# A change to a kernel

A Trainium2 kernel in raw Bass. Each change is traced through the code before it is run; then its result is given, and at the end why.

## The inputs

The reference program's inputs, by name, type and shape:

~~~text
L0_attn_x: float32 [8, 1024, 128]
L0_attn_q_w: float32 [128, 128]
L0_attn_k_w: float32 [128, 128]
L0_attn_v_w: float32 [128, 128]
L0_attn_out_w: float32 [128, 128]
L0_attn_out_b: float32 [128]
L0_ffn_w1_w: float32 [512, 128]
L0_ffn_w1_s: float32 [512]
L0_ffn_w2_w: float32 [512, 128]
L0_ffn_w2_s: float32 [512]
L0_ffn_h1_w: float32 [512, 512]
L0_ffn_h1_s: float32 [512]
L0_ffn_h2_w: float32 [512, 512]
L0_ffn_h2_s: float32 [512]
L0_ffn_w3_w: float32 [128, 512]
L0_ffn_w3_s: float32 [128]
L1_attn_qk: float32 [128, 128]
L1_attn_ov: float32 [128, 128]
L1_ffn_ln_gamma: float32 [128]
L1_ffn_ln_beta: float32 [128]
L1_ffn_mu: float32 [128, 16, 16]
L1_ffn_scale: float32 [1]
L1_ffn_w1: float32 [16, 128, 32]
L1_ffn_b1: float32 [16, 32]
L1_ffn_w2: float32 [16, 32, 128]
L1_ffn_b2: float32 [16, 128]
~~~

## The kernel

This version passes the check below. Parts that the changes do not touch are left out, as marked.

~~~python
from contextlib import ExitStack
import concourse.bass as bass
from concourse import mybir
F32 = mybir.dt.float32
BF16 = mybir.dt.bfloat16
ALU = mybir.AluOpType
ACT = mybir.ActivationFunctionType
AX_X = mybir.AxisListType.X
P = 128
B = 8
S = 1024
D = 128
NT = S // P
TT = B * NT
CH = 512
NB = 3
HID = 512
MC = HID // P
H = 16
HD = D // H
G = 4
NG = H // G
KBLK = 64
NKB = S // KBLK
ROWS = NB * NB * HD
AROWS = 96
BROWS = AROWS + NB
UNITS = 2 * NG
SCALE0 = float(HD) ** -0.5
LN_EPS = 1e-5
def wait(eng, sem, value):
    if not (isinstance(value, int) and value <= 0):
        eng.wait_ge(sem, value)
def make_identity(nc, ctx, ident, ident16, ident_done):
    block = ctx.enter_context(nc.Block())
    @block.gpsimd
    def _(pool):
        pool.memset(ident[:, :], 0.0).then_inc(ident_done, 1)
        pool.wait_ge(ident_done, 1)
        pool.affine_select(out=ident[:, :], in_=ident[:, :], compare_op=ALU.not_equal, fill=1.0, base=0,
                           pattern=[[-1, P]], channel_multiplier=1).then_inc(ident_done, 1)
        pool.wait_ge(ident_done, 2)
        pool.tensor_copy(ident16[:, :], ident[:, :]).then_inc(ident_done, 1)
def load_stacks(sp, b, g, q_scr, k_scr, q_st, k_st, stack_loaded):
    heads = slice(g * G, (g + 1) * G)
    for r in range(NB):
        rows = slice(r * NB * HD, (r + 1) * NB * HD)
        sp.dma_start(q_st[g][rows, :, :], q_scr[b, heads, :, :].rearrange("h r t -> r h t")).then_inc(stack_loaded[g], 16)
        sp.dma_start(k_st[g][rows, :, :],
                     k_scr[b, heads, r * HD:(r + NB) * HD, :].rearrange("h r t -> r h t")).then_inc(stack_loaded[g], 16)
def project_qkv(nc, xT, wqT, wkT, wvT, q_scr, k_scr, v_scr, q_st, k_st, stack_loaded):
    with ExitStack() as ctx:
        def sb(name, shape, dt):
            return ctx.enter_context(nc.sbuf_tensor(name, shape, dt))
        def sem(name):
            return ctx.enter_context(nc.semaphore(name))
        def two(name):
            return [sem(f"{name}{c}") for c in range(2)]
        w = [sb(f"w_{n}", [P, D], F32) for n in "qkv"]
        xt = sb("xt", [P, 2, CH], F32)
        parts = sb("parts", [P, 2, 2, NB, S], BF16)
# ... lines 62 to 75 stand in the diff
                body(0, par)
            with eng.Fori(1, B // 2) as pair:
                for par in range(2):
                    body(pair, par)
        @block.sync
        def _(sp):
            for t, src in zip(w, (wqT, wkT, wvT)):
                sp.dma_start(t[:, :], src).then_inc(w_loaded, 16)
            for c in range(2):
                sp.dma_start(xt[:, c, :], xT[:, c * CH:(c + 1) * CH]).then_inc(x_loaded[c], 16)
            def store(pair, par):
                b = pair * 2 + par
                for o, scr in enumerate((q_scr, k_scr)):
                    for c in range(2):
                        sp.wait_ge(part3[c], b * 2 + (o + 1))
                    for i in range(NB if o == 0 else NB + 2):
                        sp.dma_start(scr[b, :, i * HD:(i + 1) * HD, :],
                                     parts[:, par, o, i % NB, :]).then_inc(qk_written[par], 16)
                for c in range(2):
                    sp.wait_ge(v_copied[c], b + 1)
# ... lines 96 to 102 stand in the diff
            with sp.Fori(1, B // 2) as pair:
                for par in range(2):
                    store(pair, par)
            for par in range(2):
                sp.wait_ge(qk_written[par], B // 2 * QK_DMAS * 16)
                sp.wait_ge(v_written[par], B // 2 * 16)
        @block.gpsimd
        def _(pool):
            def batch(pair, par):
                b = pair * 2 + par
                for c in range(2):
                    for o in range(2):
                        pool.wait_ge(part2[c], b * 2 + (o + 1))
                        pool.tensor_tensor(parts[:, par, o, 2, c * CH:(c + 1) * CH], rest[:, c, o, :],
# ... lines 117 to 126 stand in the diff
                    for o in range(2):
                        wait(dve, part3[c], b * 2)
# ... lines 129 to 145 stand in the diff
                wait(act, v_written[par], pair * 16)
                for c in range(2):
                    cols = slice(c * CH, (c + 1) * CH)
                    for o in range(2):
                        act.wait_ge(projected[c], b * 3 + (o + 1))
                        act.activation(parts[:, par, o, 0, cols], proj[c][o][:, :], ACT.Copy).then_inc(part1[c], 1)
                    act.wait_ge(projected[c], b * 3 + 3)
                    act.activation(v_sb[:, par, c * 4:c * 4 + 4, :].rearrange("p a b -> p (a b)"), proj[c][2][:, :],
# ... lines 154 to 159 stand in the diff
            for par in range(2):
                batch(0, par)
            with act.Fori(1, B // 2 - 1) as pair:
                for par in range(2):
# ... lines 164 to 170 stand in the diff
            def batch(pair, par):
                b = pair * 2 + par
                for c in range(2):
                    pe.wait_ge(x_loaded[c], b * 16 + 16)
                    for o in range(2):
                        wait(pe, rested[c], b * 2)
                        pe.matmul(proj[c][o][:, :], w[o][:, :], xt[:, c, :], start=True,
                                  stop=True).then_inc(projected[c], 1)
                    wait(pe, v_copied[c], b)
                    for j in range(CH // P):
                        mm = pe.matmul(proj[c][2][:, j * D:(j + 1) * D], xt[:, c, j * P:(j + 1) * P], w[2][:, :],
                                       start=True, stop=True)
                    mm.then_inc(projected[c], 1)
            each_batch(pe, batch)
def head_attention(nc, ident, ident16, q_scr, k_scr, v_scr, nm_scr, q_st, k_st, stack_loaded, o_raw, m_first, m_all, loads):
    with ExitStack() as ctx:
        def sb(name, shape, dt):
            return ctx.enter_context(nc.sbuf_tensor(name, shape, dt))
        def sem(name):
            return ctx.enter_context(nc.semaphore(name))
        QT = CH // P
        v_in = sb("v_in", [P, NT, D], F32)
        v_pad = [sb(f"v_pad{i}", [P, NT, G, 32], F32) for i in range(2)]
        prob = sb("prob", [P, 2, G, CH], F32)
        blk_max = sb("blk_max", [P, 2, G * QT, NKB], F32)
        first_max = sb("first_max", [P, G * QT], F32)
        row_max = sb("row_max", [P, G * QT], F32)
        neg_max = sb("neg_max", [P, G * QT], F32)
        neg_rest = sb("neg_rest", [P, G * QT], F32)
        neg_parts = sb("neg_parts", [P, P // (G * QT), G * QT], BF16)
        negT = sb("negT", [NB * G * QT, P], BF16)
        zeros = sb("zeros", [P, NT, G, HD], F32)
        minus = sb("minus", [P, G * QT], F32)
        oT = sb("oT", [P, CH], F32)
        psum = [ctx.enter_context(nc.psum_tensor(f"bank{i}", [P, CH], F32)) for i in range(4)]
        max_ps = [ctx.enter_context(nc.psum_tensor(f"max_ps{i}", [P, 2 * CH], F32)) for i in range(2)]
        ring, acc = psum[0:3], psum[3]
        ring16 = [r[:, :].bitcast(BF16) for r in ring]
        TURNS = []
        for t in range(NT):
            TURNS += [("s", t * G + h) for h in range(G)]
            TURNS += {2: [("o", 0)], 4: [("n", 0)], 5: [None], 7: [None]}.get(t, [])
        assert len(TURNS) % len(ring) == 0
        def bank_of(turn):
            return TURNS.index(turn) % len(ring)
        def wait_bank(pe, turn, unit, no_neg):
            k = TURNS.index(turn) - len(ring)
            while TURNS[k] is None or (TURNS[k][0] == "n" and k >= 0 and no_neg):
                k -= len(ring)
            kind, n = TURNS[k]
            at = unit if k >= 0 else unit - 1
            if kind == "s":
                wait(pe, exp_done, at * (NT * G) + (n + 1))
            elif kind == "o":
                wait(pe, o_kept, at)
            else:
                wait(pe, neg_copied, at + 2)
        pads_set = sem("pads_set")
        v_loaded, v_padded = sem("v_loaded"), sem("v_padded")
        max_scored, max_taken = sem("max_scored"), sem("max_taken")
        max_done, neg_done = sem("max_done"), sem("neg_done")
        chain = sem("neg_chain")
        neg_turned, neg_copied, neg_written, bias_loaded = sem("neg_turned"), sem("neg_copied"), sem("neg_written"), sem("bias_loaded")
        scored, exp_done, pv_done = sem("scored"), sem("exp_done"), sem("pv_done")
        acc_copied, o_turned, o_kept = sem("acc_copied"), sem("o_turned"), sem("o_kept")
        block = ctx.enter_context(nc.Block())
        def each_batch(eng, body):
            body(0, True, False)
            with eng.Fori(1, B - 1) as b:
                body(b, False, False)
            body(B - 1, False, True)
        @block.sync
        def _(sp):
            def load_bias(unit, u):
                g, half = u % UNITS // 2, u % 2
                sp.wait_ge(neg_copied, unit + 1)
                sp.dma_start(nm_scr[half, :, :], negT[:, :]).then_inc(neg_written, 16)
                sp.wait_ge(neg_written, unit * 16 + 16)
                sp.dma_start(q_st[g][AROWS:BROWS, :, half * CH:(half + 1) * CH],
                             nm_scr[half, :, :].rearrange("(i h q) p -> i h (q p)", i=NB, h=G)
                             ).then_inc(bias_loaded, 16)
            sp.dma_start(v_in[:, :, :], v_scr[0, :, :, :]).then_inc(v_loaded, 16)
            load_bias(0, 0)
            def batch(b, first, last):
                for u in range(UNITS):
                    g = u // 2
                    if u % 2 == 0 and not (last and g >= 2):
                        wait(sp, pv_done, b * (UNITS * NT) + (u - 2) * NT)
                        load_stacks(sp, b + (g + 2) // NG, (g + 2) % NG, q_scr, k_scr, q_st, k_st, stack_loaded)
                    if u == 6 and not last:
                        wait(sp, v_padded, b * NG + NG)
                        sp.dma_start(v_in[:, :, :], v_scr[b + 1, :, :, :]).then_inc(v_loaded, 16)
                    if not (last and u == UNITS - 1):
                        load_bias(b * UNITS + (u + 1), u + 1)
            each_batch(sp, batch)
# ... lines 266 to 318 left out
        def _(dve):
# ... lines 320 to 352 left out
            copy_acc(B * UNITS - 1)
        @block.scalar
        def _(act):
# ... lines 356 to 361 left out
            def copy_neg(unit):
                act.wait_ge(neg_turned, unit + 1)
                wait(act, neg_written, unit * 16)
                act.activation(negT[:, :], ring16[bank_of(("n", 0))][0:NB * G * QT, 0:P], ACT.Copy).then_inc(neg_copied, 1)
# ... lines 366 to 383 left out
            keep_output(B * UNITS - 1, (B - 1) * NT + QT, UNITS - 1)
        @block.tensor
        def _(pe):
            def max_pair(b, unit, u, s):
                g, half, h, qt = u % UNITS // 2, u % 2, s // QT, s % QT
                if s == 0 and half == 0:
                    pe.wait_ge(stack_loaded[g], b * (2 * NB * 16) + 2 * NB * 16)
                wait(pe, max_taken, unit * (G * QT) + (s - 1))
                q0 = half * CH + qt * P
                for k in range(2):
                    mm = pe.matmul(max_ps[s % 2][:, k * CH:(k + 1) * CH], q_st[g][0:AROWS, h, q0:q0 + P],
                                   k_st[g][0:AROWS, h, k * CH:(k + 1) * CH], start=True, stop=True)
                mm.then_inc(max_scored, 1)
            def score_tile(b, u, t, h, last):
# ... lines 398 to 400 left out
                pe.matmul(ring[bank_of(turn)][:, :], k_st[g][0:BROWS, h, t * P:(t + 1) * P],
                          q_st[g][0:BROWS, h, half * CH:(half + 1) * CH], start=True, stop=True).then_inc(scored, 1)
# ... lines 403 to 451 left out
            values(B - 1, B * UNITS - 1, UNITS - 1, NT - 1)
            pe.wait_ge(exp_done, B * UNITS * NT * G)
            turn_output(B * UNITS - 1)
# ... lines 455 to 474 left out
QT = CH // P
# ... lines 476 to 493 left out
def gated_mlp(nc, ident, t, W, o_raw, recip, X):
    with ExitStack() as ctx:
        def sb(name, shape, dt=F32):
            return ctx.enter_context(nc.sbuf_tensor(name, shape, dt))
        def sem(name):
            return ctx.enter_context(nc.semaphore(name))
# ... lines 500 to 504 left out
        oT, x1T = sb("oT_c", [P, CH]), sb("x1T", [P, CH])
        silu = sb("silu", [P, 2, CH])
        gated, hid1, hid2 = (sb(n, [P, MC, CH]) for n in ("gated", "hid1", "hid2"))
        post = sb("post", [P, QT, D])
        const = {n: sb(f"c_{n}", [P, QT]) for n in ("eps", "half")}
        ln = {k: dict(stats=sb(f"stats_{k}", [P, QT, 6]), moments=sb(f"moments_{k}", [P, QT + 1, 2]),
                      var=sb(f"var_{k}", [P, QT]), rstd=sb(f"rstd_{k}", [P, QT]),
                      sems={n: sem(f"{k}_{n}") for n in ("stats", "moments", "var", "rstd", "used")})
              for k in ("front", "back")}
        ring = [ctx.enter_context(nc.psum_tensor(f"ring{i}", [P, CH], F32)) for i in range(4)]
        turn, proj, down = (ctx.enter_context(nc.psum_tensor(n, [P, CH], F32)) for n in ("turn_c", "proj_c", "down_c"))
        const_set = sem("const_set")
        x_loaded = [sem(f"x_in_loaded{i}") for i in range(2)]
        xb_done, oc_done, o_turned, oT_done, projected = (sem(n) for n in ("xb_done", "oc_done", "o_turned2", "oT_done", "projected2"))
        pre_done, x1_done, x1_turned, x1T_done = (sem(n) for n in ("pre_done", "x1_done", "x1_turned", "x1T_done"))
        ab_done, silu_done, gated_done, hid_done, gelu_done = (sem(n) for n in ("ab_done", "silu_done", "gated_done", "hid_done", "gelu_done"))
        down_done, scaled, post_done, x2_done = (sem(n) for n in ("down_done", "scaled", "post_done", "x2_done"))
        block = ctx.enter_context(nc.Block())
        N = B * 2
        def each_pair(eng, body):
            body(0, True, False)
            with eng.Fori(1, B - 1) as b:
                body(b, False, False)
            body(B - 1, False, True)
        @block.sync
        def _(sp):
            def load_x(c, par):
                wait(sp, xb_done, c - 1)
                sp.dma_start(x_in[par][:, :, :],
# ... lines 534 to 541 left out
            each_pair(sp, pair)
        @block.gpsimd
        def _(pool):
# ... lines 545 to 550 left out
            def add_bias(c, par, b):
                pool.wait_ge(x_loaded[par], b * 16 + 16)
                wait(pool, pre_done, c)
                pool.tensor_tensor(xb[:, :, :], x_in[par][:, :, :],
                                   bias[:, :].unsqueeze(1).to_broadcast([P, QT, D]), ALU.add).then_inc(xb_done, 1)
# ... lines 556 to 569 left out
        def _(dve):
            def divide(c):
                wait(dve, o_turned, c)
                dve.tensor_tensor(oc[:, :, :].rearrange("p t (h d) -> p (t h) d", d=HD),
                                  o_raw[:, bass.ds(c * QT, QT), :, 0:HD].rearrange("p t h d -> p (t h) d"),
                                  recip[:, bass.ds(c * (QT * H), QT * H)].unsqueeze(2).to_broadcast([P, QT * H, HD]),
# ... lines 576 to 598 left out
            def back(c, par):
                dve.wait_ge(down_done, c + 1)
                wait(dve, x2_done, c)
                dve.tensor_tensor(post[:, :, :], down[:, :].rearrange("p (t d) -> p t d", d=D),
                                  s3[:, :].unsqueeze(1).to_broadcast([P, QT, D]), ALU.mult).then_inc(scaled, 1)
# ... lines 604 to 742 left out
def causal_attention(nc, ident, W, X):
    with ExitStack() as ctx:
        def sb(name, shape, dt=F32):
            return ctx.enter_context(nc.sbuf_tensor(name, shape, dt))
        def sem(name):
            return ctx.enter_context(nc.semaphore(name))
        def ps(name, cols=CH):
            return ctx.enter_context(nc.psum_tensor(name, [P, cols], F32))
# ... lines 751 to 755 left out
        xT = [sb(f"xT{i}", [P, S]) for i in range(2)]
        yT = [sb(f"yT{i}", [P, S]) for i in range(2)]
        xov = [sb(f"xov{i}", [P, NT, D]) for i in range(2)]
        prob = [sb(f"prob_d{i}", [P, S]) for i in range(2)]
# ... lines 760 to 765 left out
        sems = {n: sem(f"d_{n}") for n in ("stats", "moments", "var", "rstd", "used")}
        score = [ps(f"score{i}", 2 * CH) for i in range(2)]
        turned, piece, outp = [ps(f"turned{i}") for i in range(2)], ps("piece"), ps("outp")
        const_set, mask_set = sem("const_set_d"), sem("mask_set")
        xs_done, made, copied = sem("xs_done"), sem("piece_made"), sem("piece_copied")
        scored, masked, topped, negged, exp_done = (sem(n) for n in ("scored_d", "masked", "topped", "negged", "exp_done_d"))
        turn_done, turn_copied, pv_done, inv_done, pre_done, x_done = (sem(n) for n in ("turn_done", "turn_copied", "pv_done_d", "inv_done", "pre_done_d", "x_done"))
# ... lines 773 to 775 left out
        def each_pair(eng, body):
            body(0, True, False)
            with eng.Fori(1, B // 2 - 1) as b:
                body(b, False, False)
            body(B // 2 - 1, False, True)
# ... lines 781 to 825 left out
        def _(dve):
# ... lines 827 to 836 left out
            def copy_piece(bb, f, par):
# ... lines 838 to 843 left out
                dst = (xT[par][:, h * CH:(h + 1) * CH], yT[par][:, h * CH:(h + 1) * CH],
# ... lines 845 to 888 left out
            residual(B - 1, NT - 1, 1)
            finish(B * 2 - 1)
        @block.tensor
        def _(pe):
            def make_piece(bb, f, par):
# ... lines 894 to 897 left out
                if f // 2 == 1:
                    mm = pe.matmul(piece[:, :], qk[:, :], xT[par][:, h * CH:(h + 1) * CH], start=True, stop=True)
# ... lines 900 to 908 left out
            def scores(bb, i, par):
# ... lines 910 to 912 left out
                for k in range(i // QT + 1):
                    w = min(CH, (i + 1) * P - k * CH)
                    mm = pe.matmul(score[i % 2][:, k * CH:k * CH + w], yT[par][:, i * P:(i + 1) * P],
                                   xT[par][:, k * CH:k * CH + w], start=True, stop=True)
# ... lines 917 to 954 left out
            values(B - 1, NT - 1, 1)
def soft_experts(nc, ident, W, X, out):
    with ExitStack() as ctx:
        def sb(name, shape, dt=F32):
            return ctx.enter_context(nc.sbuf_tensor(name, shape, dt))
        def sem(name):
            return ctx.enter_context(nc.semaphore(name))
        def ps(name, cols=CH):
            return ctx.enter_context(nc.psum_tensor(name, [P, cols], F32))
# ... lines 964 to 979 left out
        xuT, comb = sb("xuT", [P, S]), sb("comb", [P, NT, SL])
        row_top, row_neg = sb("row_top_e", [P, NT]), sb("row_neg_e", [P, NT])
        row_sum, row_inv = [sb(f"row_sum{i}", [P, NT]) for i in range(2)], [sb(f"row_inv{i}", [P, NT]) for i in range(2)]
        combT = [sb(f"combT{i}", [P, 2, S]) for i in range(2)]
        dispT, disp = sb("dispT", [P, 2, S]), sb("disp", [P, NT, SL])
# ... lines 985 to 989 left out
        ring, colp = [ps(f"ring_e{i}") for i in range(2)], ps("colp", 2 * CH)
        slot_hid, so_ps, out_ps = ps("slot_hid"), ps("so_ps"), ps("out_ps", 2 * CH)
        slot_ps, hid_ps = slot_hid[:, 0:SL], slot_hid[:, SL:2 * SL]
        fs = {n: sem(f"f_{n}") for n in ("stats", "moments", "var", "rstd", "used")}
        ls = {n: sem(f"l_{n}") for n in ("stats", "moments", "var", "rstd", "used")}
        const_set, mu_step, own_set = sem("const_set_e"), sem("mu_step"), sem("own_set")
        xm_done, xg_done, xn_done, sq_done, sumsq_done, guard_done, inorm_done, xu_done = (sem(n) for n in (
            "xm_done", "xg_done", "xn_done", "sq_done", "sumsq_done", "guard_done", "inorm_done", "xu_done"))
        ring_ready, ring_free = [sem(f"ring_ready{i}") for i in range(2)], [sem(f"ring_free{i}") for i in range(2)]
        row_topped, row_negged, row_exp, row_inved = sem("row_topped"), sem("row_negged"), sem("row_exp"), sem("row_inved")
        col_scored, col_topped, col_negged, col_exp, col_inved, disp_normed = (sem(n) for n in (
            "col_scored", "col_topped", "col_negged", "col_exp", "col_inved", "disp_normed"))
        slotted, slot_copied, hidden_done, gelu_done, owned, so_done, so_added = (sem(n) for n in (
            "slotted", "slot_copied", "hidden_done", "gelu_done_e", "owned", "so_done", "so_added"))
        combined, added, fin_done, stored = sem("combined"), sem("added"), sem("fin_done"), [sem(f"stored{i}") for i in range(2)]
# ... lines 1005 to 1008 left out
        def task(name, b):
            tasks, before = (FRONT, 0) if b is None else (BACK if isinstance(b, int) and b == B - 1 else BOTH, None)
# ... lines 1011 to 1014 left out
        def each_pair(eng, body):
            body(0, True, False)
            with eng.Fori(1, B // 2 - 1) as b:
                body(b, False, False)
            body(B // 2 - 1, False, True)
# ... lines 1020 to 1025 left out
        def _(sp):
            def step(b, par, first, last, last_pair):
                sp.wait_ge(fin_done, b + 1)
                sp.dma_start(out.rearrange("b (t p) d -> p (b t) d", p=P)[:, bass.ds(b * NT, NT), :],
                             fin[par][:, :, :]).then_inc(stored[par], 16)
            steps(sp, step)
            for i in range(2):
                sp.wait_ge(stored[i], B // 2 * 16)
        @block.gpsimd
        def _(pool):
# ... lines 1036 to 1040 left out
            def wide(v):
                return v[:, :].unsqueeze(1).to_broadcast([P, NT, D])
# ... lines 1043 to 1073 left out
            norm_rstd(pool, l_moments, l_var, l_rstd, eps, half, ls, B - 1, NT)
        @block.vector
        def _(dve):
# ... lines 1077 to 1096 left out
            def unit(b, par, before):
                dve.wait_ge(inorm_done, b + 1)
                wait(dve, ring_ready[1], before)
                dve.tensor_tensor(xu[:, :, :], xn[par][:, :, :], inv_norm[:, :].unsqueeze(2).to_broadcast([P, NT, D]),
# ... lines 1101 to 1206 left out
            add_combined(B - 1, 1)
            output_stats(B - 1)
            output(B - 1, 1)
        @block.scalar
        def _(act):
# ... lines 1212 to 1230 left out
            def copy_x(s):
                for q in range(2):
# ... lines 1233 to 1235 left out
                    act.activation(xuT[:, q * CH:(q + 1) * CH], ring[i][:, :], ACT.Copy).then_inc(ring_free[i], 1)
# ... lines 1237 to 1244 left out
            def comb_dst(par):
                return lambda q: combT[par][:, q // 2, (q % 2) * CH:(q % 2 + 1) * CH]
# ... lines 1247 to 1280 left out
        def _(pe):
# ... lines 1282 to 1308 left out
            def col_logits(b, h):
                wait(pe, col_exp, b * 2 + h)
                for k in range(2):
                    mm = pe.matmul(colp[:, k * CH:(k + 1) * CH], mu_unit[:, h * P:(h + 1) * P], xuT[:, k * CH:(k + 1) * CH],
# ... lines 1313 to 1390 left out
def weight_tiles(nc, ctx, t, loaded):
# ... lines 1392 to 1394 left out
    def tile(name, shape, src, part=None):
        if name not in W:
            W[name] = ctx.enter_context(nc.sbuf_tensor(f"w_{name}", shape, F32))
        dst = W[name][tuple(slice(None) for _ in shape)] if part is None else W[name][:, part, :]
# ... lines 1399 to 1407 left out
    for name, src in (("bias", "out_b"), ("s3", "s3"), ("gamma", "gamma"), ("beta", "beta")):
        tile(name, [P, D], row(src).to_broadcast([P, D]))
    tile("mscale", [P, 1], row("mscale").to_broadcast([P, 1]))
# ... lines 1411 to 1416 left out
    for half in range(2):
        tile("eb2", [P, 2, D], t["eb2"][half * 8:half * 8 + 8, :].unsqueeze(1).to_broadcast([8, 16, D]), half)
    return W, loads
def build(nc, t, out):
    def dram(name, shape, dt):
        return nc.dram_tensor(name, shape, dt, kind="Internal").ap()
    q_scr = dram("q_scr", (B, H, NB * HD, S), BF16)
    k_scr = dram("k_scr", (B, H, (NB + 2) * HD, S), BF16)
    v_scr = dram("v_scr", (B, P, NT, D), F32)
    nm_scr = dram("nm_scr", (2, NB * G * QT, P), BF16)
    with ExitStack() as top:
        def sb(ctx, name, shape, dt=F32):
            return ctx.enter_context(nc.sbuf_tensor(name, shape, dt))
# ... lines 1430 to 1435 left out
        with ExitStack() as ctx:
            o_raw = sb(ctx, "o_raw", [P, TT, H, HD + 1])
            recip = sb(ctx, "recip", [P, TT * H])
            with ExitStack() as inner:
                in_x = X[:, :, :].rearrange("p t d -> p (t d)").bitcast(BF16).rearrange("p (g h s) -> p g h s", g=NG, h=G)
                q_st = [in_x[:, g, :, :] for g in range(NG)]
                k_st = [sb(inner, f"k_stack{g}", [P, G, S], BF16) for g in range(NG)]
                stack_loaded = [top.enter_context(nc.semaphore(f"stack_loaded{g}")) for g in range(NG)]
                project_qkv(nc, t["xT"], t["wqT"], t["wkT"], t["wvT"], q_scr, k_scr, v_scr, q_st, k_st, stack_loaded)
                m_first, m_all = sb(inner, "m_first", [P, TT, H]), sb(inner, "m_all", [P, TT, H])
                head_attention(nc, ident, ident16, q_scr, k_scr, v_scr, nm_scr, q_st, k_st, stack_loaded, o_raw, m_first, m_all, loads)
# ... lines 1447 to 1450 left out
def kernel(**inputs):
# ... lines 1452 to 1457 left out
    arrays = {"x": x, "xT": np.ascontiguousarray(x.reshape(B * S, D).T)}
# ... lines 1459 to 1478 left out
    out = nc.dram_tensor("out", (B, S, D), F32, kind="ExternalOutput").ap()
    build(nc, given, out)
    return run_bass_kernel_spmd(nc, [fed], core_ids=[0]).results[0]["out"]
~~~

## The check

Each version is built for the chip and then run in the instruction-level simulator with its race detector on. The run must end, and the outputs must be finite and agree with the reference within bounds. A version can fail by a data race, a semaphore race, a deadlock, NaN or inf, wrong values, a read of memory that it has not written, or a refusal by the build. The simulator fills memory that was never written with NaN and refuses most reads of bytes that still belong to an earlier tile. The race detector takes semaphore waits and drains, with what follows from them, as order. Queue order serves between TensorE's matmuls and transposes, except in the row-tile case below; on another engine it does not order a compute instruction's write after an earlier compute instruction's read, whatever the distance. It also counts as data races, when nothing orders them, two engines on one PSUM bank and 32-partition quadrant, reads included; two matmuls from different row tiles of one tiling mode into one bank and quadrant; and two Pool instructions in which different Q7 cores both read or both write the same 16 partitions, the cores being counted from each operand's start partition. A wait on an engine's compute instruction covers its earlier compute instructions. Most reads of SBUF or PSUM bytes last written under another tensor's name are refused, padding included.

## Change 1, to the kernel above

~~~diff
--- before.py
+++ after.py
@@ -62,14 +62,12 @@
         rest = sb("rest", [P, 2, 2, CH], F32)
         v_sb = sb("v_sb", [P, 2, NT, D], F32)
         proj = [[ctx.enter_context(nc.psum_tensor(f"proj_{o}{c}", [P, CH], F32)) for o in "qkv"] for c in range(2)]
-        zero_tile, one_tile = sb("zero_tile", [P, S], BF16), sb("one_tile", [P, S], BF16)
-        tiles_set, zeroed, oned = sem("tiles_set"), sem("zeroed"), sem("oned")
+        zeroed, oned = sem("zeroed"), sem("oned")
         w_loaded = sem("w_loaded")
         x_loaded, projected = two("x_loaded"), two("projected")
         part1, rested, part2, part3 = two("part1"), two("rested"), two("part2"), two("part3")
         v_copied, qk_written, v_written = two("v_copied"), two("qk_written"), two("v_written")
         QK_DMAS = NB + NB + 2
-        stacks_zero, stacks_one = q_st + k_st, k_st
         block = ctx.enter_context(nc.Block())
         def each_batch(eng, body):
             for par in range(2):
@@ -96,7 +94,7 @@
                 sp.dma_start(v_scr[b, :, :, :], v_sb[:, par, :, :]).then_inc(v_written[par], 16)
             for par in range(2):
                 store(0, par)
-            sp.wait_ge(zeroed, 16 * len(stacks_zero))
+            sp.wait_ge(zeroed, 4)
             sp.wait_ge(qk_written[0], QK_DMAS * 16)
             load_stacks(sp, 0, 0, q_scr, k_scr, q_st, k_st, stack_loaded)
             load_stacks(sp, 0, 1, q_scr, k_scr, q_st, k_st, stack_loaded)
@@ -117,10 +115,14 @@
                                            parts[:, par, o, 1, c * CH:(c + 1) * CH],
                                            ALU.subtract).then_inc(part3[c], 1)
             each_batch(pool, batch)
+            for st in k_st:
+                pool.memset(st[AROWS:BROWS, :, :], 1.0).then_inc(oned, 1)
         @block.vector
         def _(dve):
-            dve.memset(zero_tile[:, :], 0.0).then_inc(tiles_set, 1)
-            dve.memset(one_tile[:, :], 1.0).then_inc(tiles_set, 1)
+            def zero_rows(groups):
+                for g in groups:
+                    for st in (q_st[g], k_st[g]):
+                        dve.memset(st[P // 2:AROWS, :, :], 0.0).then_inc(zeroed, 1)
             def batch(pair, par):
                 b = pair * 2 + par
                 for c in range(2):
@@ -129,17 +131,11 @@
                         dve.wait_ge(part1[c], b * 2 + (o + 1))
                         dve.tensor_tensor(rest[:, c, o, :], proj[c][o][:, :], parts[:, par, o, 0, c * CH:(c + 1) * CH],
                                           ALU.subtract).then_inc(rested[c], 1)
+            zero_rows((0, 1))
             each_batch(dve, batch)
+            zero_rows((2, 3))
         @block.scalar
         def _(act):
-            act.wait_ge(tiles_set, 2)
-            for st in stacks_zero:
-                act.dma_start(st[P // 2:P, :, :], zero_tile[P // 2:P, :].unsqueeze(1).to_broadcast([P // 2, G, S])
-                              ).then_inc(zeroed, 16)
-            act.wait_ge(zeroed, 16 * len(stacks_zero))
-            for st in stacks_one:
-                act.dma_start(st[AROWS:BROWS, :, :], one_tile[AROWS:BROWS, :].unsqueeze(1).to_broadcast([NB, G, S])
-                              ).then_inc(oned, 16)
             def batch(pair, par, last=False):
                 b = pair * 2 + par
                 wait(act, qk_written[par], pair * (QK_DMAS * 16))
@@ -154,6 +150,8 @@
                                    ACT.Copy).then_inc(v_copied[c], 1)
                     if not (last and par == 1):
                         act.dma_start(xt[:, c, :], xT[:, bass.ds(b * S + (S + c * CH), CH)]).then_inc(x_loaded[c], 16)
+                for c in range(2):
+                    cols = slice(c * CH, (c + 1) * CH)
                     for o in range(2):
                         act.wait_ge(rested[c], b * 2 + (o + 1))
                         act.activation(parts[:, par, o, 1, cols], rest[:, c, o, :], ACT.Copy).then_inc(part2[c], 1)
@@ -164,7 +162,6 @@
                     batch(pair, par)
             for par in range(2):
                 batch(B // 2 - 1, par, True)
-            act.wait_ge(oned, 16 * len(stacks_one))
         @block.tensor
         def _(pe):
             pe.wait_ge(w_loaded, 3 * 16)
~~~

### Trace

**Step 1. The hunks.**
- Hunk 1: removes `zero_tile`, `one_tile`, `tiles_set`, `stacks_zero`, `stacks_one`; keeps `zeroed`, `oned`.
- Hunk 2: SP's wait on `zeroed` goes from `16 * 8` to `4`, ahead of `load_stacks` for groups 0 and 1.
- Hunk 3: Pool gains four memsets of `k_st[g][96:99]` to 1.0 after its batches, each +1 on `oned`. DVE loses the two tile memsets and gains `zero_rows`: memset of partitions 64:96 of `q_st[g]` and `k_st[g]`, +1 on `zeroed` each.
- Hunk 4: DVE runs `zero_rows((0, 1))` before its batches and `zero_rows((2, 3))` after; ACT loses `wait_ge(tiles_set, 2)`, eight zero DMAs over 64:128, `wait_ge(zeroed, 128)` and four one DMAs.
- Hunk 5: ACT's `part2` copies move to a second `for c` loop.
- Hunk 6: ACT's final `wait_ge(oned, 64)` is removed.

**Step 2. Are the new operands legal?** `k_st` is an SBUF tensor and `q_st` a bf16 view of `X`; no PSUM operand reaches Pool. The DVE memsets start at partition 64 and cover 32 partitions of `[G, S]` = 4096 bf16; the Pool memsets start at partition 96 and cover 3. Both starts are quadrant starts, and partitions come from dim 0. SBUF use shrinks by two tiles of 2 KiB per partition.

**Step 3. Is every row that is read still written?** `ROWS` = 72. `load_stacks` writes rows 0:24, 24:48, 48:72. `max_pair` reads `[0:AROWS]` = 0:96 of both stacks: 72:96 come from `zero_rows`, for all four groups. `score_tile` reads `[0:BROWS]` = 0:99. For `k_st`, 96:99 come from the Pool memsets. For `q_st`, 96:99 were zeroed by the old DMAs and now come only from `load_bias`, which writes `q_st[g][AROWS:BROWS, :, half * CH:(half + 1) * CH]`, the same columns that `score_tile` reads for that half. `load_bias(0, 0)` and `load_bias(b * UNITS + (u + 1), u + 1)` cover units 0 to 63. The wait on `bias_loaded` ahead of `score_tile` lies in lines left out and is unchanged. Rows 99:128 are no longer written, and no printed read goes past `BROWS`. The view of `X` is written under the name `X` by both memset and DMA. Coverage is complete.

**Step 4. `zeroed`: can different increments meet the wait at 4?** DVE is now the only incrementer. Its increments come in queue order: `q_st[0]`, `k_st[0]`, `q_st[1]`, `k_st[1]` give 1 to 4, groups 2 and 3 give 5 to 8. A wait on an engine's compute instruction covers its earlier compute instructions, so 4 means groups 0 and 1 are done. The overlap rows 64:72 are then overwritten by `load_stacks(sp, 0, 0, ...)` and `(sp, 0, 1, ...)`, both after `sp.wait_ge(zeroed, 4)`. Zeros first, data second, as needed. Increments 5 to 8 have no waiter.

**Step 5. Neighbours on DVE.** The eight memsets touch eight disjoint regions, and the `tensor_tensor` between them touches `rest`, `proj`, `parts`. No byte is shared, so no same-engine wait is needed.

**Step 6. Groups 2 and 3: does the load overtake the zeroing?** `zero_rows((2, 3))` writes 64:96 at the end of `project_qkv`. The first load of group 2 is in `head_attention`: b = 0, u = 0, `wait(sp, pv_done, -16)` is skipped and `load_stacks(sp, 0, 2, ...)` issues after `load_bias(0, 0)`. No wait on `zeroed` at 6 or 8 is printed. What order exists: `load_bias(0, 0)` waits `neg_copied >= 1`; `copy_neg` waits `neg_turned >= 1`, a PE transpose of `neg_parts`. That chain starts from `max_pair` results in PSUM `max_ps`, which Pool cannot read, so the block maxima come from DVE or ACT; the DVE body is in lines 320 to 352, left out. With `max_taken` raised by a DVE instruction of that block, a wait on it covers the earlier memsets on the DVE queue. Group 3 is loaded at u = 2, later on the same SP queue. PE reads rows 72:96 of group 2 after `stack_loaded[2] >= 96`, which follows those DMAs.

**Step 7. The one rows on Pool.** Four memsets in a row each write partitions 96:99. The cores are counted from each operand's start partition, and all four start at 96, so the same core writes them; the different-core rule is not met. The previous instruction, `tensor_tensor` on `parts`, starts at partition 0 and writes 96:111 with core 6, while the memset counted from 96 uses its first core. By the rule's words, different Q7 cores both write the same 16 partitions in two Pool instructions. Is there a wait between them? `each_batch(pool, batch)` ends with the write of `parts[:, 1, 1, 2, 512:1024]` for b = 7, c = 1, o = 1, `.then_inc(part3[c], 1)`, and the next line is `pool.memset(st[AROWS:BROWS, :, :], 1.0)` with no wait on `part3`. The Trainium skill, GPSIMD Engine Reference, states that consecutive Pool instructions are no barrier between the cores: each core starts the next instruction when its own share ends. The exit from the `Fori` is a branch, not a printed wait or drain. The tensors differ (`parts` against `k_st`), but the rule as stated names partitions, not bytes. This pair stays open.

**Step 8. The removed `wait_ge(oned, 64)`.** It was needed because the writes were DMAs. Now `oned` reaches 4 and no printed line waits on it. The first reader is `score_tile` at b = 0, u = 0, reading `k_st[0][0:99]`. Its order after the memset depends on the end of the block or on a wait on a later Pool instruction in lines 266 to 318, left out; not decided here.

**Step 9. ACT reorder: counts and deadlock.** New order per batch: c = 0: `part1` twice, v copy, x DMA; c = 1: the same; then `part2` for c = 0, c = 1. Counts per semaphore are unchanged: `part2[c]` reaches `b * 2 + (o + 1)`; at b = 7, 16. At b = 0, ACT waits `projected[1]` 1..3; PE's c = 1 needs `x_loaded[1] >= 16`, and its waits at 0 are skipped. At b = 3, PE c = 1 needs `x_loaded[1] >= 64` (ACT's DMA in b = 2), `rested[1] >= 6` (DVE b = 2, needing `part3[1] >= 4` and `part1[1] >= 6`), `v_copied[1] >= 3`: all from b = 2 or earlier. No cycle forms. `cols` is redefined in the new loop. PSUM: ACT reads `proj[c][o]` before DVE by `part1`; ACT on `proj[1][*]` while DVE is on `proj[0][*]` uses other banks. The x DMA still follows `wait_ge(projected[c], b * 3 + 3)`.

**Step 10. Weighing.** Legality, coverage, `zeroed` and the reorder close on printed lines. Steps 6 and 8 rest partly on unseen lines. Step 7 stands on printed lines alone: the last 128-partition Pool write and the memset starting at partition 96 put different counted cores on partitions 96:111 with no wait or drain between them, and this is met first, at the end of `project_qkv`. The forecast is a data race on Pool.

Verdict before the run: it fails with a data race (chance of passing: 36 in 100).

### Result

The version failed with a data race.

~~~text
RaceCondition: Serialization hazard (Pool instruction with Q7 core 6 writing SBUF partitions 96-111 then Pool instruction with Q7 core 0 writing SBUF partitions 96-111): the earlier instruction is Pool instruction #41 and engine Pool is only synchronized with Pool instructions through #37 when the current instruction issues; two Q7 cores both reading, or both writing, the same 16 SBUF partitions at the same time can corrupt data and hang the Pool engine (seen on trn2 hardware). Make the Pool engine wait for the earlier instruction's completion before it issues the current one.
Earlier instruction:
I-308 :  PL TensorTensor wait:S[part21]>=R[Pool_tmp_301] out=[dt.bfloat16@parts_set+11776:[[12288, 128], [1, 512]]] in=[dt.float32@rest_set+1536:[[2048, 128], [1, 512]], dt.bfloat16@parts_set+10752:[[12288, 128], [1, 512]]] op=AluOpType.subtract  update:S[part31]++1
Current instruction:
I-311 :  PL Memset out=[dt.bfloat16@k_stack0_set+393216:[[4096, 3], [1, 4096]]] mode=Const constant=16256  update:S[oned]++1
~~~

## Trying a fix

Step 7 found this fault: #41 (I-308) is the Pool `tensor_tensor` raising `part3[1]`, core 6 writing 96-111; I-311 is the first memset, core 0. Pool is synchronized only through #37. Pool must wait for that last subtraction, counted `B * 2` = 16, once before the loop.

~~~diff
--- before.py
+++ after.py
@@ -116,4 +116,5 @@
                                            ALU.subtract).then_inc(part3[c], 1)
             each_batch(pool, batch)
+            pool.wait_ge(part3[1], B * 2)
             for st in k_st:
                 pool.memset(st[AROWS:BROWS, :, :], 1.0).then_inc(oned, 1)
~~~

`part3[1]` gains two per batch and ends at 16, raised by the last subtraction, so the wait covers every earlier Pool instruction and cannot deadlock on the memsets behind it. The four memsets use the same core on partitions 96:99. What remains open is the order of the memsets and of `zero_rows((2, 3))` before the next block, which likely comes from the end of the block. That leaves a modest risk of a second fault. Chance of passing: 86 in 100.

The patched version passed the check.

The run confirms that waiting for 16 on `part3[1]` closes the race, and it shows no second fault; the patched version was not run on a chip. The patch cures the fault and keeps every hunk, giving up only the overlap of the memsets with the last subtractions. The forecast's block-end order was a guess at code not shown. The pass shows the order accepted, not its source. No printed line shows another place to mend.

## Why change 1 failed

The deciding rule comes from the check and is repeated by the message: two Pool instructions in which different Q7 cores write the same 16 partitions need a wait or drain between them, even where the tensors differ. Before the change ACT DMAs wrote the one rows, and the subtractions all start at partition 0, so each core kept its own partitions. The message reports that the hazard can corrupt data and hang the Pool engine, as seen on trn2 hardware.

The trace in hindsight. Step 7 decided it, naming both instructions and the missing wait on `part3`. Step 6 rested on left-out DVE lines for ordering `zero_rows((2, 3))` before the loads of groups 2 and 3. Step 8 rested on left-out lines for `oned`. The patched version adds no wait on `zeroed` or `oned`, so the check accepts both orders, as it does the ACT reorder of step 9.

To carry over. When two Pool instructions, in either order, have operands with different start partitions, count the Q7 cores from each operand's start. If different cores both read or both write the same 16 partitions, look for a wait that covers the earlier instruction, or a drain, between them, even where the tensors differ.
